# A change to a kernel

A Trainium2 kernel in raw Bass. Each change is traced through the code before it is run; then its result is given, and at the end why.

## The inputs

The reference program's inputs, by name, type and shape:

~~~text
x: float32 [4, 1024, 256]
ctx_1024: float32 [4, 77, 256]
mask_BxS2_bf1: bool [4, 77]
g_xattn: float32 [1]
g_ffn: float32 [1]
L0_xattn_wq_w: float32 [256, 256]
L0_xattn_wq_b: float32 [256]
L0_xattn_wk_w: float32 [256, 256]
L0_xattn_wk_b: float32 [256]
L0_xattn_wv_w: float32 [256, 256]
L0_xattn_wv_b: float32 [256]
L0_xattn_wo_w: float32 [256, 256]
L0_xattn_wo_b: float32 [256]
L0_ffn_wf: float32 [256, 256]
L0_ffn_uf: float32 [256, 256]
L0_ffn_bf: float32 [256]
L0_ffn_wi: float32 [256, 256]
L0_ffn_ui: float32 [256, 256]
L0_ffn_bi: float32 [256]
L0_ffn_wc: float32 [256, 256]
L0_ffn_uc: float32 [256, 256]
L0_ffn_bc: float32 [256]
L0_ffn_wo: float32 [256, 256]
L0_ffn_uo: float32 [256, 256]
L0_ffn_bo: float32 [256]
L0_ffn_in_c: float32 [256]
~~~

## The kernel

This version passes the check below. Parts that the changes do not touch are left out, as marked.

~~~python
from contextlib import ExitStack
import concourse.bass as bass
from concourse import mybir
ALU = mybir.AluOpType
ACT = mybir.ActivationFunctionType
AX = mybir.AxisListType
F32 = mybir.dt.float32
F32R = mybir.dt.float32r
BF16 = mybir.dt.bfloat16
U8 = mybir.dt.uint8
P = 128
B, N, D, H, DH, NK, TOPK = 4, 1024, 256, 16, 16, 77, 64
KD = D // P
T = B * N // P
IT = T // 2
IB = N // (2 * P)
HK = H * NK
DROP = NK - TOPK
HB = 6
HC = P // DH
KC = (HK + P - 1) // P
VW = 3 * (DH + 1)
BIG = 2.0 ** 126
EPS = 1e-5
def chunk_heads(c):
    first = c * P // NK
    return first, (min((c + 1) * P, HK) - 1) // NK - first + 1
def rows(c):
    return min(P, HK - c * P)
def at_least(eng, sem, n, most=None):
    if isinstance(n, int):
        if most is not None:
            n = min(n, most)
        if n <= 0:
            return
    eng.wait_ge(sem, n)
def hold(eng, held, sem, n, most=None):
    if isinstance(n, int):
        at_least(eng, sem, n, most)
        return
    eng.wait_ge(sem, n)
    eng.sem_inc(held, 1)
def pipeline(eng, slot, start, last, begin, end):
    for i in range(start, last):
        for u in range(2):
            slot(i, u)
def own_banks(k):
    return isinstance(k, int) and k == IT - 2
def slot_is(i, n):
    return isinstance(i, int) and i == n
FIRST_HEADS = 12
PART = (2, 2, 0, 1)
SHARE = (4, 3, 1, 1)
def there(t, n=T):
    return not isinstance(t, int) or 0 <= t < n
FIRST, LAST = -3, IT + 1
BEGIN, END = IT + 1, IT + 1
def build(nc, x, ctxT, mask, w_attn, w_ffn, cols, brows, gates, out):
    x_rows = x.rearrange("b n d -> (b n) d")
    out_rows = out.rearrange("b n d -> (b n) d")
    with ExitStack() as stack:
        def sb(name, shape, dt=F32):
            return stack.enter_context(nc.sbuf_tensor(name, shape, dt))
        def ps(name, shape, dt=F32):
            return stack.enter_context(nc.psum_tensor(name, shape, dt))
        def sem(name):
            return stack.enter_context(nc.semaphore(name))
# ... lines 68 to 71 left out
        state_l = sb("state_l", [P, 3, KD, 2 * P], F32R)
        kbd = sb("kbd", [P, B, KD, HC, NK])
        vbd = sb("vbd", [P, B, KC, VW])
        wa = sb("wa", [P, 2, KD, D])
        wfh, wfl = sb("wfh", [P, 8, KD, D], F32R), sb("wfl", [P, 8, KD, D], F32R)
        col = sb("col", [P, 7, KD])
        half = sb("half", [P, 7, KD])
        kbias = sb("kbias", [P, KD])
        brow = sb("brow", [P, 3, D])
        gcol = sb("gcol", [P, 2])
        tg = sb("tg", [P, 2])
# ... lines 83 to 93 left out
        xT = sb("xT", [P, KD, 2, P])
        qT = sb("qT", [P, KD, 2, P])
        neg = sb("neg", [P, 2, H, NK])
        kept = sb("kept", [P, 2, H, NK])
# ... lines 98 to 114 left out
        o += KC * H
        cmask = stage[:, o:o + HC]
        o += HC
        ctx_in = stage[:, o:o + KD * B * NK].rearrange("p (k n) -> p k n", k=KD)
        o += KD * B * NK
# ... lines 120 to 123 left out
        keysT = keysT.rearrange("p (m b n) -> p m b n", m=KD, b=B)
        vals = probT[0:NK, 1, 0:8, :].rearrange("p c n -> p (c n)").rearrange("p (b d) -> p b d", b=B)
        ustate = neg[:].rearrange("p u h n -> p (u h n)")[:, 0:IB * 2 * D]
        ustate = ustate.rearrange("p (j u d) -> p j u d", j=IB, u=2)
        s_ps = ps("s_ps", [P, 3, 512])
        pt_ps = [ps(f"pt_ps{n}", [P, 512]) for n in range(2)]
        c_ps = ps("c_ps", [P, 512])
        o_ps = ps("o_ps", [P, 512])
        g_ps = ps("g_ps", [P, 512])
        w_in, ctx_come, wqo_come, ffn_come = sem("w_in"), sem("ctx_come"), sem("wqo_come"), sem("ffn_come")
        x_in, held = sem("x_in"), sem("held")
        row_set = sem("row_set")
        pool_set, dve_set, act_set = sem("pool_set"), sem("dve_set"), sem("act_set")
        keys_ps, keys_sb, kbd_set = sem("keys_ps"), sem("keys_sb"), sem("kbd_set")
        vals_ps, vals_sb = sem("vals_ps"), sem("vals_sb")
        vrow_ps, vrow_sb = sem("vrow_ps"), sem("vrow_sb")
        ln1_stat, ln1_var, ln1_eps, rstd1 = sem("ln1_stat"), sem("ln1_var"), sem("ln1_eps"), sem("rstd1")
# ... lines 141 to 145 left out
        score_ps, raw_in, neg_in = sem("score_ps"), sem("raw_in"), sem("neg_in")
        min_in, top1_in, left_in, top2_in, top2_cut, kept_in = (
            sem("min_in"), sem("top1_in"), sem("left_in"), sem("top2_in"), sem("top2_cut"), sem("kept_in"))
        mag_in = sem("mag_in")
        probT_ps, probT_in, ctx_ps, rden_in, ctxn_in = (
            sem("probT_ps"), sem("probT_in"), sem("ctx_ps"), sem("rden_in"), sem("ctxn_in"))
        ctxT_ps, ctxT_in, attn_ps, biased, x2_in = (
            sem("ctxT_ps"), sem("ctxT_in"), sem("attn_ps"), sem("biased"), sem("x2_in"))
        yhat_in, yT_ps, yT_in, yTl_in = sem("yhat_in"), sem("yT_ps"), sem("yT_in"), sem("yTl_in")
        f_in, i_in = sem("f_in"), sem("i_in")
        wfh_in, wfl_in, state_h_in, state_l_in = (
            sem("wfh_in"), sem("wfl_in"), sem("state_h_in"), sem("state_l_in"))
        gate_ps, gate_done, old_part, input_part, state_in = (
            sem("gate_ps"), sem("gate_done"), sem("old_part"), sem("input_part"), sem("state_in"))
        u_ps, u_in, sum_in, last_sum_in, h_in, fin_in, stored = (
            sem("u_ps"), sem("u_in"), sem("sum_in"), sem("last_sum_in"), sem("h_in"), sem("fin_in"),
            sem("stored"))
        setup_banks = (o_ps, g_ps, c_ps)
        def gate_bank(k, g):
            if own_banks(k):
                return s_ps[:, g]
            if isinstance(k, int) and k == IT - 1:
                return (g_ps[:], pt_ps[1][:], s_ps[:, 0])[g]
            return g_ps[:]
        def state_bank(j):
            return (g_ps[:], o_ps[:], s_ps[:, 2], s_ps[:, 1])[j]
        block = stack.enter_context(nc.Block())
        @block.sync
        def _(sp):
            sp.dma_start(ctx_in, ctxT.rearrange("(k p) n -> p k n", p=P)).then_inc(ctx_come, 16)
            sp.dma_start(wkv, w_attn[0:2].rearrange("a (k p) n -> p a k n", p=P)).then_inc(ctx_come, 16)
            sp.dma_start(col[:], cols.rearrange("p (a k) -> p a k", k=KD)).then_inc(w_in, 16)
            sp.dma_start(gcol[:], gates).then_inc(w_in, 16)
            def load(i):
                sp.dma_start(xres[:, bass.ds(2 * i, 2), :],
                             x_rows[bass.ds(2 * P * i, 2 * P), :].rearrange("(u p) d -> p u d", p=P)
                             ).then_inc(x_in, 16)
            load(0)
            sp.dma_start(mask8, mask.rearrange("p (b n) -> p b n", b=B)).then_inc(w_in, 16)
            sp.dma_start(brow[:], brows).then_inc(w_in, 16)
            sp.dma_start(wa[:], w_attn[2:4].rearrange("a (k p) n -> p a k n", p=P)).then_inc(wqo_come, 16)
            sp.wait_ge(x_in, 16)
            load(1)
            sp.dma_start(wf, w_ffn.rearrange("a (k p) n -> p a k n", p=P)).then_inc(ffn_come, 16)
            with sp.Fori(2, IT) as i:
                hold(sp, held, x_in, 16 * i)
                load(i)
            with sp.Fori(0, IB) as j:
                for b in range(B):
                    hold(sp, held, fin_in, B * j + b + 1)
                    sp.dma_start(out_rows[bass.ds(2 * P * (IB * b + j), 2 * P), :]
                                 .rearrange("(u p) d -> p u d", p=P),
                                 xres[:, bass.ds(2 * (IB * b + j), 2), :]).then_inc(stored, 16)
            sp.wait_ge(stored, 16 * IT)
        @block.gpsimd
        def _(pool):
            nc.gpsimd.memset(ident[:], 0.0).then_inc(pool_set, 1)
            nc.gpsimd.memset(cmask, 1.0).then_inc(pool_set, 1)
            nc.gpsimd.memset(hmask, 1.0).then_inc(pool_set, 1)
            nc.gpsimd.memset(minus_half[:], -0.5).then_inc(pool_set, 1)
            nc.gpsimd.memset(first_row[:], 0.0).then_inc(row_set, 1)
            pool.wait_ge(row_set, 1)
            nc.gpsimd.memset(first_row[0:1], 1.0).then_inc(row_set, 1)
            pool.wait_ge(pool_set, 4)
            nc.gpsimd.affine_select(out=ident[:], in_=ident[:], compare_op=ALU.not_equal, fill=1.0, base=0,
                                    pattern=[[-1, P]], channel_multiplier=1).then_inc(pool_set, 1)
            nc.gpsimd.affine_select(out=cmask, in_=cmask, compare_op=ALU.is_ge, fill=0.0, base=0,
                                    pattern=[[-DH, HC]], channel_multiplier=1).then_inc(pool_set, 1)
            nc.gpsimd.affine_select(out=hmask, in_=hmask, compare_op=ALU.is_ge, fill=0.0, base=0,
                                    pattern=[[P, KC], [-NK, H]], channel_multiplier=1).then_inc(pool_set, 1)
            pool.wait_ge(pool_set, 7)
            nc.gpsimd.affine_select(out=cmask, in_=cmask, compare_op=ALU.is_ge, fill=0.0, base=DH - 1,
                                    pattern=[[DH, HC]], channel_multiplier=-1).then_inc(pool_set, 1)
            nc.gpsimd.affine_select(out=hmask, in_=hmask, compare_op=ALU.is_ge, fill=0.0, base=NK - 1,
                                    pattern=[[-P, KC], [NK, H]], channel_multiplier=-1).then_inc(pool_set, 1)
            pool.wait_ge(pool_set, 9)
            for c in range(KC):
                h0, nh = chunk_heads(c)
                ones = vbd[:, :, c, :].rearrange("p b (h d) -> p b h d", d=DH + 1)[:, :, 0:nh, DH]
                nc.gpsimd.tensor_copy(ones, hmask[:, c:c + 1, h0:h0 + nh].broadcast_to([P, B, nh])
                                      ).then_inc(pool_set, 1)
            pool.wait_ge(dve_set, 6)
            def inverse_deviation(t, mv, ve, rs, nm, var_in, eps_in, rs_in, rstd, applied):
                hold(pool, held, var_in, t + 1)
                nc.gpsimd.tensor_scalar(ve[:], mv[:, 1:2], EPS, None, ALU.add).then_inc(eps_in, 1)
                at_least(pool, eps_in, t + 1)
                at_least(pool, applied, t)
                nc.gpsimd.tensor_tensor(rs[:], ve[:], minus_half[:], ALU.pow).then_inc(rs_in, 1)
                hold(pool, held, rs_in, t + 1)
                nc.gpsimd.tensor_scalar(nm[:], mv[:, 0:1], rs[:], -1.0, ALU.mult, ALU.mult).then_inc(rstd, 1)
            def slot(i, u):
# ... lines 237 to 249 left out
                if there(t + 1):
                    s, v = t + 1, 1 - u
                    at_least(pool, min_in, s + 1)
                    nc.gpsimd.tensor_tensor(neg[:, v], neg[:, v],
                                            negmin[:, v].rearrange("p (h o) -> p h o", o=1)
                                            .broadcast_to([P, H, NK]), ALU.add).then_inc(neg_in, 1)
                if there(t + 3):
                    s = t + 3
                    hold(pool, held, xhat_in, s + 1)
                    nc.gpsimd.tensor_tensor(xres[:, bass.ds(s, 1), :], xres[:, bass.ds(s, 1), :],
                                            tgbo[:].rearrange("p (o d) -> p o d", o=1), ALU.add
                                            ).then_inc(biased, 1)
                if u == 0 and there(i - 1, IT):
# ... lines 263 to 265 left out
                if u == 1 and slot_is(i, -1):
                    pool.wait_ge(keys_sb, KD)
                    for b in range(1, B):
                        for m in range(KD):
                            nc.gpsimd.tensor_tensor(kbd[:, b, m], keysT[:, m, b:b + 1, :].broadcast_to([P, HC, NK]),
                                                    cmask.rearrange("p (h o) -> p h o", o=1).broadcast_to([P, HC, NK]),
                                                    ALU.mult).then_inc(kbd_set, 1)
                if u == 1 and slot_is(i, 0):
# ... lines 274 to 277 left out
            def input_gate(k):
                hold(pool, held, gate_done, 4 * k + 2)
                nc.gpsimd.tensor_scalar(gate_in[:, 1], gate_in[:, 1], 0.5, 0.5, ALU.mult, ALU.add
                                        ).then_inc(i_in, 1)
            def new_state(k):
# ... lines 283 to 289 left out
                hold(pool, held, input_part, k + 1)
                nc.gpsimd.tensor_tensor(state[:, :, bass.ds((k % IB) * 2 * P, 2 * P)],
                                        gate_in[:, 0].rearrange("p (k n) -> p k n", k=KD),
                                        gate_in[:, 1].rearrange("p (k n) -> p k n", k=KD), ALU.add
                                        ).then_inc(state_in, 1)
            def old_part_of(k):
                hold(pool, held, gate_done, 4 * (k) + 1)
                nc.gpsimd.tensor_scalar(gate_in[:, 0], gate_in[:, 0], 0.5, 0.5, ALU.mult, ALU.add
                                        ).then_inc(f_in, 1)
                hold(pool, held, f_in, k + 1)
                nc.gpsimd.tensor_tensor(gate_in[:, 0].rearrange("p (k n) -> p k n", k=KD),
                                        gate_in[:, 0].rearrange("p (k n) -> p k n", k=KD),
                                        state[:, :, bass.ds(((k) % IB) * 2 * P, 2 * P)], ALU.mult
                                        ).then_inc(old_part, 1)
            def state_low(k):
                hold(pool, held, state_h_in, k + 1)
                nc.gpsimd.tensor_tensor(state_l[:, bass.ds(k % 2, 1)].rearrange("p o k n -> p (o k) n"),
                                        state[:, :, bass.ds((k % IB) * 2 * P, 2 * P)],
                                        state_h[:, bass.ds(k % 2, 1)].bitcast(F32)
                                        .rearrange("p o k n -> p (o k) n"), ALU.subtract
                                        ).then_inc(state_l_in, 1)
            def last_sums(j):
                pool.wait_ge(u_in, j + 1)
                pool.wait_ge(gate_done, 4 * (IB * (B - 1) + j + 1))
                for b in range(SHARE[j], B):
                    nc.gpsimd.tensor_tensor(hpre[:, IB * b + j], hpre[:, IB * b + j], ustate[:, j], ALU.add
                                            ).then_inc(last_sum_in, 1)
            pipeline(pool, slot, FIRST, LAST, BEGIN, END)
            new_state(IT - 2)
            last_sums(1)
            old_part_of(IT - 1)
            input_gate(IT - 1)
            for j in range(2, IB):
                last_sums(j)
        @block.vector
        def _(dve):
            dve.wait_ge(w_in, 64)
            nc.vector.tensor_scalar(kbias[:], col[:, 1], -0.25, None, ALU.mult).then_inc(dve_set, 1)
            nc.vector.tensor_scalar(half[:], col[:], 0.5, None, ALU.mult).then_inc(dve_set, 1)
            nc.vector.tensor_scalar(mbias[:], mask8, -BIG, BIG, ALU.mult, ALU.add).then_inc(dve_set, 1)
            nc.vector.tensor_reduce(anyk[:], mask8, AX.X, ALU.max).then_inc(dve_set, 1)
            dve.wait_ge(dve_set, 4)
            nc.vector.tensor_scalar(escale[:], anyk[:], -1.0, None, ALU.mult).then_inc(dve_set, 1)
            dve.wait_ge(act_set, 1)
            nc.vector.tensor_scalar(tgbo[:], brow[:, 1], tg[:, 0:1], None, ALU.mult).then_inc(dve_set, 1)
            def set_up_keys():
                dve.wait_ge(pool_set, 9)
                dve.wait_ge(keys_sb, KD)
                for m in range(KD):
                    nc.vector.tensor_tensor(kbd[:, 0, m], keysT[:, m, 0:1, :].broadcast_to([P, HC, NK]),
                                            cmask.rearrange("p (h o) -> p h o", o=1).broadcast_to([P, HC, NK]),
                                            ALU.mult).then_inc(kbd_set, 1)
            def set_up_state():
                dve.wait_ge(pool_set, 9)
                nc.vector.tensor_copy(sel.rearrange("k (h n) -> k h n", h=H),
                                      ident[0:NK, 0:NK].rearrange("p (o n) -> p o n", o=1)
                                      .broadcast_to([NK, H, NK])).then_inc(dve_set, 1)
                for j in range(IB):
                    nc.vector.tensor_copy(state[:, :, j * 2 * P:(j + 1) * 2 * P],
                                          col[:, 6, :].rearrange("p (k o) -> p k o", o=1)
                                          .broadcast_to([P, KD, 2 * P])).then_inc(state_in, 1)
                for b in range(0, B, 2):
                    dve.wait_ge(vals_ps, b // 2 + 1)
                    nc.vector.tensor_tensor(vals[:, b:b + 2],
                                            setup_banks[b // 2][0:NK, 0:2 * D].rearrange("p (b d) -> p b d", b=2),
                                            brow[0:NK, 0:1].broadcast_to([NK, 2, D]), ALU.add
                                            ).then_inc(vals_sb, 1)
            def set_up_values(chunks):
                for c in chunks:
                    h0, nh = chunk_heads(c)
                    dve.wait_ge(vrow_ps, c + 1)
                    v_out = vbd[0:rows(c), :, c, :].rearrange("p b (h d) -> p b h d", d=DH + 1)[:, :, 0:nh, 0:DH]
                    v_in = setup_banks[c % 3][0:rows(c), 0:B * nh * DH]
                    nc.vector.tensor_tensor(v_out, v_in.rearrange("p (b h d) -> p b h d", b=B, d=DH),
                                            hmask[0:rows(c), c:c + 1, h0:h0 + nh].rearrange("p o (h d) -> p o h d", d=1)
                                            .broadcast_to([rows(c), B, nh, DH]), ALU.mult).then_inc(vrow_sb, 1)
            def largest(top, u, heads):
                for h in heads:
                    done = nc.vector.max(top[:, h], neg[:, u, h])
                return done
            def take_out(dst, top, u, heads):
                for h in heads:
                    done = nc.vector.match_replace(dst[:, u, h], top[:, h], neg[:, u, h], -BIG)
                return done
            def slot(i, u):
                t = 2 * i + u
                if u == 0 and slot_is(i, IT):
                    state_low(0)
                if there(t):
                    hold(dve, held, neg_in, t + 1)
                    largest(top1, u, range(FIRST_HEADS))
                if there(t - 2):
                    s = t - 2
                    at_least(dve, biased, s + 1)
                    at_least(dve, attn_ps, s + 1)
                    nc.vector.scalar_tensor_tensor(xres[:, bass.ds(s, 1), :],
                                                   o_ps[:, D:2 * D].rearrange("p (o d) -> p o d", o=1),
                                                   tg[:, 0:1], xres[:, bass.ds(s, 1), :], ALU.mult, ALU.add
                                                   ).then_inc(x2_in, 1)
                if there(t):
                    largest(top1, u, range(FIRST_HEADS, H)).then_inc(top1_in, 1)
                if there(t - 2):
                    s = t - 2
                    hold(dve, held, x2_in, s + 1)
                    hold(dve, held, rstd2, s)
                    nc.vector.bn_stats(st2[:], xres[:, bass.ds(s, 1), :]).then_inc(ln2_stat, 1)
                if there(t):
                    hold(dve, held, top1_in, t + 1)
                    take_out(neg, top1, u, range(H - FIRST_HEADS))
                if there(t - 2):
                    hold(dve, held, ln2_stat, t - 1)
                    nc.vector.bn_aggr(mv2[:], st2[:]).then_inc(ln2_var, 1)
                if there(t):
                    take_out(neg, top1, u, range(H - FIRST_HEADS, H)).then_inc(left_in, 1)
                if u == 1 and slot_is(i, -1):
                    set_up_values(range(3))
                if there(t + 1):
                    s, v = t + 1, 1 - u
                    at_least(dve, raw_in, s + 1)
                    nc.vector.tensor_reduce(negmin[:, v], neg[:, v], AX.X, ALU.min, negate=True
                                            ).then_inc(min_in, 1)
                if slot_is(i, -2) and u == 1:
# ... lines 412 to 419 left out
                if u == 0 and slot_is(i, IT):
                    sums(0)
                cv = c_ps[:, 0:H * (DH + 1)].rearrange("p (h d) -> p h d", d=DH + 1)
                if there(t - 1):
                    at_least(dve, ctx_ps, t)
                    nc.vector.reciprocal(rden[:], cv[:, :, DH]).then_inc(rden_in, 1)
                if there(t + 5):
                    s = t + 5
                    hold(dve, held, x_in, 16 * (i + 3 + u))
                    hold(dve, held, rstd1, s)
                    nc.vector.bn_stats(st1[:], xres[:, bass.ds(s, 1), :]).then_inc(ln1_stat, 1)
                if there(t):
                    at_least(dve, top2_in, t + 1)
                    nc.vector.memset(top2[:, :, DROP - 8:8], -BIG).then_inc(top2_cut, 1)
                if there(t - 1):
                    s, v = t - 1, 1 - u
                    at_least(dve, ctxT_ps, s - 1)
                    at_least(dve, rden_in, s + 1)
                    nc.vector.tensor_tensor(ctxn[:, v].rearrange("p (h d) -> p h d", d=DH), cv[:, :, 0:DH],
                                            rden[:].rearrange("p (h o) -> p h o", o=1).broadcast_to([P, H, DH]),
                                            ALU.mult).then_inc(ctxn_in, 1)
                if there(t + 5):
                    hold(dve, held, ln1_stat, t + 6)
                    nc.vector.bn_aggr(mv1[:], st1[:]).then_inc(ln1_var, 1)
                if there(t):
                    at_least(dve, probT_ps, 3 * (t - 1))
# ... lines 446 to 449 left out
            def state_low(j):
                dve.wait_ge(last_h_in, j + 1)
                nc.vector.tensor_tensor(state_l[:, PART[j]], state[:, :, j * 2 * P:(j + 1) * 2 * P],
                                        state_h[:, PART[j]].bitcast(F32), ALU.subtract).then_inc(last_l_in, 1)
            def sums(j):
                dve.wait_ge(u_ps, j + 1)
                dve.wait_ge(kept_in, T)
                nc.vector.tensor_tensor(ustate[:, j], state_bank(j).rearrange("p (u d) -> p u d", u=2),
                                        brow[:, 2:3].broadcast_to([P, 2, D]), ALU.add).then_inc(u_in, 1)
                dve.wait_ge(u_in, j + 1)
                dve.wait_ge(gate_done, 4 * (IB * (B - 1) + j + 1))
                for b in range(SHARE[j]):
                    nc.vector.tensor_tensor(hpre[:, IB * b + j], hpre[:, IB * b + j], ustate[:, j], ALU.add
                                            ).then_inc(sum_in, 1)
            def finish(j):
                for b in range(B):
                    k = IB * b + j
                    dve.wait_ge(h_in, B * j + b + 1)
                    nc.vector.scalar_tensor_tensor(xres[:, 2 * k:2 * k + 2], hpre[:, k], tg[:, 1:2],
                                                   xres[:, 2 * k:2 * k + 2], ALU.mult, ALU.add
                                                   ).then_inc(fin_in, 1)
            pipeline(dve, slot, FIRST, LAST, BEGIN, END)
            state_low(1)
            dve.wait_ge(yT_in, IT)
            nc.vector.tensor_tensor(yTl[:].rearrange("p k u n -> p (k u n)"), pt_ps[0][:],
                                    yTh[:].rearrange("p k u n -> p (k u n)").bitcast(F32), ALU.subtract
                                    ).then_inc(yTl_in, 1)
# ... lines 477 to 480 left out
            dve.wait_ge(i_in, IT)
            nc.vector.tensor_tensor(gate_in[:, 1], gate_in[:, 1], gate_in[:, 2], ALU.mult).then_inc(input_part, 1)
            dve.wait_ge(old_part, IT)
            dve.wait_ge(input_part, IT)
# ... lines 485 to 493 left out
        def _(act):
# ... lines 495 to 501 left out
            def exps(i, u, groups):
                s, v, b = 2 * i + u - 1, 1 - u, i // IB if u == 1 else (i - 1) // IB
                at_least(act, ctx_ps, s - 1)
                for g in groups:
# ... lines 506 to 511 left out
                    else:
                        nc.scalar.activation(probT[:, v, 8], bank[:, 0:P], ACT.Exp,
                                             scale=escale[:, bass.ds(b, 1)])
                        nc.scalar.activation(probT[0:rows(9), v, 9], bank[0:rows(9), P:2 * P], ACT.Exp,
                                             scale=escale[0:rows(9), bass.ds(b, 1)]).then_inc(probT_in, 1)
            def gate(k, g):
                hold(act, held, gate_ps, 4 * k + g + 1)
# ... lines 519 to 531 left out
            def state_high(k):
                hold(act, held, state_in, k + 1)
                hold(act, held, gate_ps, 4 * (k - 2) + 3)
                nc.scalar.activation(state_h[:, bass.ds(k % 2, 1)].rearrange("p o k n -> p (o k) n"),
                                     state[:, :, bass.ds((k % IB) * 2 * P, 2 * P)], ACT.Copy
                                     ).then_inc(state_h_in, 1)
            def tanhs(j):
                for b in range(B):
                    if b < SHARE[j]:
                        act.wait_ge(sum_in, sum(SHARE[:j]) + b + 1)
                    else:
                        act.wait_ge(last_sum_in, B * j - sum(SHARE[:j + 1]) + b + 1)
                    nc.scalar.activation(hpre[:, IB * b + j], hpre[:, IB * b + j], ACT.Tanh).then_inc(h_in, 1)
            def slot(i, u):
                t = 2 * i + u
# ... lines 547 to 642 left out
            def last_high(j):
                act.wait_ge(state_in, IT + j + 1)
                if j == 1:
                    act.wait_ge(u_ps, 1)
                elif j == 2:
                    act.wait_ge(gate_ps, 4 * (IT - 2) + 3)
                elif j == 3:
                    act.wait_ge(last_parts, 1)
                nc.scalar.activation(state_h[:, PART[j]], state[:, :, j * 2 * P:(j + 1) * 2 * P], ACT.Copy
                                     ).then_inc(last_h_in, 1)
# ... lines 653 to 658 left out
            tanhs(1)
            act.wait_ge(state_in, IB + IT - 1)
            gate(IT - 1, 0)
            gate(IT - 1, 1)
            gate(IT - 1, 2)
            last_high(3)
            gate(IT - 1, 3)
            for j in range(2, IB):
                tanhs(j)
        @block.tensor
        def _(pe):
            mm = nc.tensor.matmul
            pe.wait_ge(ctx_come, 32)
            for m in range(KD):
                for k in range(KD):
                    last = mm(pt_ps[m][:, 0:B * NK], wkv[:, 0, k, m * P:(m + 1) * P], ctx_in[:, k],
                              start=(k == 0), stop=(k == KD - 1))
                last.then_inc(keys_ps, 1)
            for b in range(B):
                for k in range(KD):
                    last = mm(setup_banks[b // 2][0:NK, b % 2 * D:(b % 2 + 1) * D],
                              ctx_in[:, k, b * NK:(b + 1) * NK], wkv[:, 1, k, :],
                              start=(k == 0), stop=(k == KD - 1))
                if b % 2:
                    last.then_inc(vals_ps, 1)
            pe.wait_ge(keys_sb, KD)
            pe.wait_ge(pool_set, 9)
            pe.wait_ge(row_set, 2)
            def set_up_values():
                pe.wait_ge(dve_set, 7)
                pe.wait_ge(vals_sb, B // 2)
                for c in range(KC):
                    h0, nh = chunk_heads(c)
                    if c >= 3:
                        pe.wait_ge(vrow_sb, c - 2)
                    mm(setup_banks[c % 3][0:rows(c), 0:B * nh * DH], sel[:, c * P:c * P + rows(c)],
                       vals[:, :, h0 * DH:(h0 + nh) * DH], start=True, stop=True).then_inc(vrow_ps, 1)
            def transposes(s, u, groups):
                for g in groups:
                    at_least(pe, probT_in, 3 * s + (g == 2))
                    for c in range(4 * g, min(4 * g + 4, KC)):
                        last = nc.tensor.transpose(pt_ps[(u + g) % 2][0:rows(c), (c % 4) * P:(c % 4 + 1) * P],
                                                   kept[:, 1 - u].rearrange("p h n -> p (h n)")
                                                   [:, c * P:c * P + rows(c)], ident[:])
                    last.then_inc(probT_ps, 1)
            def of_state(k, g, m):
                return [(w[:, 2 * g + 1, kk, m * P:(m + 1) * P],
                         part[:, bass.ds(k % 2, 1), kk].rearrange("p o n -> p (o n)"))
                        for w, part in ((wfh, state_h), (wfh, state_l), (wfl, state_h)) for kk in range(KD)]
            def of_input(g, m, factors):
                return [(w[:, 2 * g, kk, m * P:(m + 1) * P], part[:, kk].rearrange("p u n -> p (u n)"))
                        for w, part in factors for kk in range(KD)]
            with_high, with_low = ((wfh, yTh), (wfl, yTh)), ((wfh, yTl),)
            def gate(k, g, chunks):
                for m in chunks:
                    dst = gate_bank(k, g)[:, m * 2 * P:(m + 1) * 2 * P]
                    products(dst, of_state(k, g, m) + of_input(g, m, with_high), stop=False)
                    if g == 0 and m == 0:
                        at_least(pe, yTl_in, k + 1)
                    done = products(dst, of_input(g, m, with_low), start=False)
                if chunks[-1] == KD - 1:
                    done.then_inc(gate_ps, 1)
            def products(dst, terms, start=True, stop=True, **checks):
                for n, (a, b) in enumerate(terms):
                    last = mm(dst, a, b, start=start and n == 0, stop=stop and n == len(terms) - 1, **checks)
                return last
            def turn_yhat(k):
                at_least(pe, yhat_in, 2 * k + 2)
                for uu in range(2):
                    for m in range(KD):
                        last = nc.tensor.transpose(pt_ps[0][:, m * 2 * P + uu * P:m * 2 * P + (uu + 1) * P],
                                                   yhat[:, uu, m * P:(m + 1) * P], ident[:])
                last.then_inc(yT_ps, 1)
            def out_input():
                for uu in range(2):
                    last = products(c_ps[:, uu * D:(uu + 1) * D],
                                    [(part[:, kk, uu], w[:, 6, kk, :]) for kk in range(KD)
                                     for w, part in ((wfh, yTh), (wfh, yTl), (wfl, yTh))])
                last.then_inc(gate_ps, 1)
            def out_state(j):
                pe.wait_ge(last_l_in, j + 1)
                if j == 0:
                    pe.wait_ge(gate_done, 4 * (IT - 3) + 3)
                elif j == 1:
                    pe.wait_ge(x2_in, T)
                else:
                    pe.wait_ge(gate_done, 4 * (IT - 2) + 3)
                for uu in range(2):
                    last = products(state_bank(j)[:, uu * D:(uu + 1) * D],
                                    [(part[:, PART[j], kk, uu * P:(uu + 1) * P], w[:, 7, kk, :]) for kk in range(KD)
                                     for w, part in ((wfh, state_h), (wfh, state_l), (wfl, state_h))])
                last.then_inc(u_ps, 1)
            def masks(i, v):
                at_least(pe, raw_in, 2 * i + 2 + v)
                for a in range(3):
                    n = min(HB, H - HB * a)
                    mm(s_ps[:, a, 0:n * NK], first_row[:],
                       mbias[:, bass.ds((i + 1) // IB, 1), :].broadcast_to([P, n, NK]), start=True, stop=True)
            def scores(i, v):
                at_least(pe, q_in, i + 2)
                for h0, h1 in ((0, HB), (HB, HC), (HC, 2 * HB), (2 * HB, H)):
                    m = h0 // HC
                    o = h0 % HB if h0 < 2 * HB else 0
                    last = mm(s_ps[:, h0 // HB, o * NK:(o + h1 - h0) * NK], qT[:, m, v],
                              kbd[:, bass.ds((i + 1) // IB, 1), m, h0 - m * HC:h1 - m * HC, :]
                              .rearrange("p b h n -> p (b h n)"), start=False, stop=True,
                              skip_group_check=True)
                last.then_inc(score_ps, 1)
            def slot(i, u):
                t = 2 * i + u
                k = i - 2
                if u == 0 and there(t + 1):
                    scores(i - 1, 1)
                if u == 0 and slot_is(i, IT):
                    out_state(0)
                if there(t + 3):
                    s = t + 3
                    at_least(pe, xhat_in, s + 1)
                    at_least(pe, probT_in, 3 * (t - 1), 3 * T)
                    at_least(pe, yT_in, k + u, IT)
                    at_least(pe, xT_in, s - 1)
                    for m in range(KD):
                        last = nc.tensor.transpose(pt_ps[1 - u][:, m * P:(m + 1) * P],
                                                   xhat[:, 1 - u, m * P:(m + 1) * P], ident[:])
                    last.then_inc(xT_ps, 1)
                if u == 1 and there(t + 1):
                    if slot_is(i, -1):
                        pe.wait_ge(kbd_set, KD)
                        pe.wait_ge(dve_set, 5)
                    if not (isinstance(i, int) and (i + 1) // IB == 0):
                        at_least(pe, kbd_set, KD * B)
                    masks(i, 0)
                    scores(i, 0)
                if u == 1 and slot_is(i, -1):
                    set_up_values()
                if there(t - 1):
                    at_least(pe, mag_in, t)
                    if u == 0:
                        at_least(pe, yT_in, k + 1, IT)
                    transposes(t - 1, u, (0,))
                if there(k, IT):
                    if u == 0:
                        at_least(pe, yT_in, k + 1)
                        at_least(pe, wfl_in, 8)
                        at_least(pe, state_l_in, k + 1)
                        if own_banks(k):
                            pe.wait_ge(raw_in, T)
                        else:
                            at_least(pe, gate_done, 4 * k - 1)
                        gate(k, 0, (0,))
                    else:
                        if not own_banks(k):
                            at_least(pe, gate_done, 4 * k + 1)
                        gate(k, 1, (0, 1))
                if there(t - 1):
                    at_least(pe, xT_in, t + 4, T)
                    transposes(t - 1, u, (1, 2))
                if there(t - 1):
                    s, v = t - 1, 1 - u
                    b = i // IB if u == 1 else (i - 1) // IB
                    at_least(pe, ctxn_in, s)
                    if u == 1:
                        at_least(pe, q_in, i + 2, IT)
                    else:
                        at_least(pe, gate_done, 4 * k)
                    for c in range(KC):
                        h0, nh = chunk_heads(c)
                        if c % 4 == 0:
                            at_least(pe, probT_in, 3 * s + c // 4 + 1)
                        last = mm(c_ps[:, h0 * (DH + 1):(h0 + nh) * (DH + 1)], probT[0:rows(c), v, c],
                                  vbd[0:rows(c), bass.ds(b, 1), c, 0:nh * (DH + 1)]
                                  .rearrange("p b n -> p (b n)"),
                                  start=(c == 0), stop=(c == KC - 1), skip_group_check=True)
                    last.then_inc(ctx_ps, 1)
                if there(k, IT):
                    if u == 0:
                        gate(k, 0, (1,))
                    else:
                        if not own_banks(k):
                            at_least(pe, gate_done, 4 * k + 2)
                        gate(k, 2, (0, 1))
                if there(t - 1):
                    s, v = t - 1, 1 - u
                    at_least(pe, x2_in, s)
                    at_least(pe, ctxn_in, s + 1)
                    for m in range(KD):
                        last = nc.tensor.transpose(o_ps[:, m * P:(m + 1) * P], ctxn[:, v, m * P:(m + 1) * P],
                                                   ident[:])
                    last.then_inc(ctxT_ps, 1)
                if u == 0 and there(i + 1, IT):
                    at_least(pe, xT_in, 2 * i + 4)
                    at_least(pe, ctxn_in, t, T)
                    at_least(pe, gate_done, 4 * k)
                    if slot_is(i, -1):
                        pe.wait_ge(wqo_come, 16)
                    if slot_is(i, 0):
                        pe.wait_ge(vrow_sb, KC)
                    for m in range(KD):
                        for kk in range(KD):
                            last = mm(c_ps[:, m * 2 * P:(m + 1) * 2 * P], wa[:, 0, kk, m * P:(m + 1) * P],
                                      xT[:, kk].rearrange("p u n -> p (u n)"), start=(kk == 0),
                                      stop=(kk == KD - 1))
                    last.then_inc(q_ps, 1)
                if u == 1 and there(t + 2):
                    masks(i, 1)
                if u == 1 and there(k + 1, IT) and not slot_is(i, IT):
                    at_least(pe, probT_in, 3 * t, 3 * T)
                    at_least(pe, xT_in, t + 4, T)
                    turn_yhat(k + 1)
                if there(t - 1):
                    s, v = t - 1, 1 - u
                    at_least(pe, ctxT_in, s + 1)
                    for m in range(KD):
                        last = mm(o_ps[:, D:2 * D], ctxnT[:, v, m], wa[:, 1, m, :], start=(m == 0),
                                  stop=(m == KD - 1))
                    last.then_inc(attn_ps, 1)
                if u == 1 and there(k, IT):
                    at_least(pe, ctxn_in, t, T)
                    at_least(pe, q_in, i + 2, IT)
                    out_input()
            pipeline(pe, slot, FIRST, LAST, BEGIN, END)
            last_k = IT - 1
            pe.wait_ge(probT_in, 3 * T)
            pe.wait_ge(yT_in, last_k)
            turn_yhat(last_k)
            out_state(1)
            pe.wait_ge(state_l_in, IT)
            pe.wait_ge(u_in, 1)
            for g in range(3):
                for m in range(KD):
                    done = products(gate_bank(last_k, g)[:, m * 2 * P:(m + 1) * 2 * P],
                                    of_state(last_k, g, m), start=(m == 0), stop=False,
                                    skip_group_check=True)
            done.then_inc(last_parts, 1)
            pe.wait_ge(yT_in, IT)
            for g in range(3):
# ... lines 895 to 898 left out
                for m in range(KD):
                    done = products(gate_bank(last_k, g)[:, m * 2 * P:(m + 1) * 2 * P],
                                    of_input(g, m, with_low), start=False, skip_group_check=True)
                done.then_inc(gate_ps, 1)
            out_state(2)
            pe.wait_ge(gate_done, 4 * last_k)
            out_input()
            out_state(3)
def kernel(**inputs):
# ... lines 908 to 911 left out
    def get(name):
        return _np.asarray(inputs[name])
    def tr(name):
        return get(name).T
    cols = ["L0_xattn_wq_b", "L0_xattn_wk_b", "L0_ffn_bf", "L0_ffn_bi", "L0_ffn_bc", "L0_ffn_bo", "L0_ffn_in_c"]
    arrays = {
        "x": get("x"),
        "ctxT": get("ctx_1024")[:, ::-1].transpose(2, 0, 1).reshape(256, 4 * 77),
        "mask": _np.broadcast_to(get("mask_BxS2_bf1").view(_np.uint8)[:, ::-1].reshape(1, -1), (128, 4 * 77)),
        "w_attn": _np.stack([tr(f"L0_xattn_w{n}_w") for n in "kvqo"]),
        "w_ffn": _np.stack([tr(f"L0_ffn_{m}{n}") for n in "fico" for m in "wu"]),
        "cols": _np.stack([get(n) for n in cols]).reshape(7, 2, 128).transpose(2, 0, 1).reshape(128, 14),
        "brows": _np.broadcast_to(_np.stack([get("L0_xattn_wv_b"), get("L0_xattn_wo_b"), get("L0_ffn_bo")]), (128, 3, 256)),
        "gates": _np.broadcast_to(_np.concatenate([get("g_xattn"), get("g_ffn")]), (128, 2)),
    }
    arrays = {f"{n}_dram": _np.ascontiguousarray(a) for n, a in arrays.items()}
    nc = _bacc.Bacc("TRN2", target_bir_lowering=False, num_devices=1)
    args = [nc.dram_tensor(n, a.shape, _mybir.dt.from_np(a.dtype), kind="ExternalInput").ap()
            for n, a in arrays.items()]
    out = nc.dram_tensor("out_dram", (4, 1024, 256), _mybir.dt.float32, kind="ExternalOutput").ap()
# ... lines 932 to 935 left out
~~~

## The check

Each version is built for the chip and then run in the instruction-level simulator with its race detector on. The run must end, and the outputs must be finite and agree with the reference within bounds. A version can fail by a data race, a semaphore race, a deadlock, NaN or inf, wrong values, a read of memory that it has not written, or a refusal by the build. The simulator fills memory that was never written with NaN and refuses most reads of bytes that still belong to an earlier tile.

## Change 1, to the kernel above

~~~diff
--- before.py
+++ after.py
@@ -17,6 +17,8 @@
 HK = H * NK
 DROP = NK - TOPK
 HB = 6
+SCORE_TILES = ((0, P, 1, 2, 4, 2, 0), (0, 64, 0, 0, 4, 0, 0), (64, P, 0, 4, 4, 1, 0), (0, 64, 1, 0, 2, 0, 4), (64, P, 1, 6, 2, 1, 4))
+HEAD_RUNS = ((0, 4, 0), (4, 2, 8), (6, 4, 4), (10, 2, 14), (12, 4, 10))
 HC = P // DH
 KC = (HK + P - 1) // P
 VW = 3 * (DH + 1)
@@ -183,7 +185,12 @@
             load(0)
             sp.dma_start(mask8, mask.rearrange("p (b n) -> p b n", b=B)).then_inc(w_in, 16)
             sp.dma_start(brow[:], brows).then_inc(w_in, 16)
-            sp.dma_start(wa[:], w_attn[2:4].rearrange("a (k p) n -> p a k n", p=P)).then_inc(wqo_come, 16)
+            sp.dma_start(wa[:, 0], w_attn[2].rearrange("(k p) n -> p k n", p=P)).then_inc(wqo_come, 16)
+            for at, n, first in HEAD_RUNS:
+                for h in range(at, at + n, 2):
+                    row, k = h % HC * DH, h // HC
+                    sp.dma_start(wa[row:row + 2 * DH, 1, k, :],
+                                 w_attn[3, (first + h - at) * DH:(first + h - at + 2) * DH, :]).then_inc(wqo_come, 16)
             sp.wait_ge(x_in, 16)
             load(1)
             sp.dma_start(wf, w_ffn.rearrange("a (k p) n -> p a k n", p=P)).then_inc(ffn_come, 16)
@@ -350,10 +357,13 @@
                                           .broadcast_to([P, KD, 2 * P])).then_inc(state_in, 1)
                 for b in range(0, B, 2):
                     dve.wait_ge(vals_ps, b // 2 + 1)
-                    nc.vector.tensor_tensor(vals[:, b:b + 2],
-                                            setup_banks[b // 2][0:NK, 0:2 * D].rearrange("p (b d) -> p b d", b=2),
-                                            brow[0:NK, 0:1].broadcast_to([NK, 2, D]), ALU.add
-                                            ).then_inc(vals_sb, 1)
+                    for at, n, first in HEAD_RUNS:
+                        done = nc.vector.tensor_tensor(
+                            vals[:, b:b + 2, at * DH:(at + n) * DH],
+                            setup_banks[b // 2][0:NK, 0:2 * D].rearrange("p (b d) -> p b d", b=2)
+                            [:, :, first * DH:(first + n) * DH],
+                            brow[0:NK, 0:1, first * DH:(first + n) * DH].broadcast_to([NK, 2, n * DH]), ALU.add)
+                    done.then_inc(vals_sb, 1)
             def set_up_values(chunks):
                 for c in chunks:
                     h0, nh = chunk_heads(c)
@@ -756,11 +766,9 @@
                        mbias[:, bass.ds((i + 1) // IB, 1), :].broadcast_to([P, n, NK]), start=True, stop=True)
             def scores(i, v):
                 at_least(pe, q_in, i + 2)
-                for h0, h1 in ((0, HB), (HB, HC), (HC, 2 * HB), (2 * HB, H)):
-                    m = h0 // HC
-                    o = h0 % HB if h0 < 2 * HB else 0
-                    last = mm(s_ps[:, h0 // HB, o * NK:(o + h1 - h0) * NK], qT[:, m, v],
-                              kbd[:, bass.ds((i + 1) // IB, 1), m, h0 - m * HC:h1 - m * HC, :]
+                for r0, r1, m, h0, n, a, o in SCORE_TILES:
+                    last = mm(s_ps[:, a, o * NK:(o + n) * NK], qT[r0:r1, m, v],
+                              kbd[r0:r1, bass.ds((i + 1) // IB, 1), m, h0:h0 + n, :]
                               .rearrange("p b h n -> p (b h n)"), start=False, stop=True,
                               skip_group_check=True)
                 last.then_inc(score_ps, 1)
@@ -850,7 +858,7 @@
                     at_least(pe, ctxn_in, t, T)
                     at_least(pe, gate_done, 4 * k)
                     if slot_is(i, -1):
-                        pe.wait_ge(wqo_come, 16)
+                        pe.wait_ge(wqo_come, 16 + 16 * H // 2)
                     if slot_is(i, 0):
                         pe.wait_ge(vrow_sb, KC)
                     for m in range(KD):
~~~

### Trace

1. The diff, hunk by hunk.
   - Constants: `SCORE_TILES`, read as (r0, r1, m, h0, n, a, o), and `HEAD_RUNS`, read as (at, n, first).
   - SP: one load of `wa` becomes one load of `wa[:, 0]` plus a load per pair of heads into `wa[row:row+32, 1, k, :]`, all on `wqo_come`.
   - DVE `set_up_state`: each bias add into `vals` becomes five adds by head run. Only the last increments `vals_sb`.
   - PE `scores`: four full-height matmuls become five, four of them on 64 rows, into `s_ps` banks 0 to 2.
   - PE wait: `wqo_come` goes from 16 to `16 + 16 * H // 2`.

2. Constants. `SCORE_TILES` uses `P`, bound above it. Global heads are 8m + h0 onward.
   - Tile 1: m=1, local 2..5, heads 10..13, bank 2 at 0.
   - Tile 2: heads 0..3, bank 0 at 0.
   - Tile 3: heads 4..7, bank 1 at 0.
   - Tile 4: m=1, local 0..1, heads 8, 9, bank 0 at 4.
   - Tile 5: m=1, local 6..7, heads 14, 15, bank 1 at 4.

   With six heads per bank, the slot order is 0 1 2 3 8 9 | 4 5 6 7 14 15 | 10 11 12 13. `HEAD_RUNS` gives at 0: 0..3; at 4: 8, 9; at 6: 4..7; at 10: 14, 15; at 12: 10..13. The two tables agree, and every head appears once.

3. Output-weight loads. The inner loop visits h = 0, 2; 4; 6, 8; 10; 12, 14, which is eight DMAs.
   - h=4: row 64, k=0, source rows from head 8.
   - h=6: row 96, k=0, head 4.
   - h=8: row 0, k=1, head 6.
   - h=14: row 96, k=1, head 12.

   Destination [32, 256] matches source [32, 256], and the eight blocks fill 128 rows for both k. No run crosses a k boundary inside a pair, because pairs start even. `w_attn` is stacked in the order "kvqo", so index 2 is q and 3 is o. `wa[:, 0]` is [P, 2, 256], as is its rearranged source. `tr` leaves input channels on rows, so permuting rows permutes the heads of the contraction.

4. Does the wait cover nine DMAs? `16 + 16 * H // 2` parses as 16 + (256 // 2) = 144. The SP increments total 16 + 8·16 = 144, so only full completion of all nine can meet it. The DMA completions may come in any order, but the Trainium skill's DMA page says partial counts say nothing about which bytes landed; here no partial count is used. The wait sits before the first q matmul (slot i = -1), while the first `attn_ps` matmul needs t - 1 ≥ 0 and is later on PE. So both halves of `wa` are written before use. Nothing waits on these loads before SP goes on to `load(1)`, so no wait cycle is formed.

5. The `vals` adds. For b = 0 and 2, the source is `setup_banks[b // 2]` reshaped to [77, 2, 256], then columns first·16 to (first+n)·16. The output slice is at·16 to (at+n)·16, and `brow` is sliced by the same `first`, so each bias follows its head. Shapes are [77, 2, 64] or [77, 2, 32] on all three operands. There is one PSUM input and one SBUF input, both starting at partition 0, which is legal for VectorE. `dve.wait_ge(w_in, 64)` has already covered `brow`.

   Is an increment on the fifth add enough for PE? The five adds sit on one DVE queue. The Trainium skill's PSUM page calls that queue strict FIFO and says an engine-attached update fires on completion; the VectorE page says a next op does not start until the pipe empties, though it warns that this is no visibility fence to a reader with no semaphore. PE does wait, `pe.wait_ge(vals_sb, B // 2)`, on the increment of the last op, by which time the other four are through. The runs have disjoint outputs and no add reads another's output. The total remains 2, matching B // 2.

6. Does the value path stay in slot order? `set_up_values` takes `vals[:, :, h0 * DH:(h0 + nh) * DH]` by slot head and masks with `hmask`, built on positions h·77. Chunks of `kept` count slot positions too. `ctxn` is thus in slot order, and step 3 places `wo` rows in that order. Keys keep their channel order, with q and k biases per channel, so no permutation is due there. The mask is the same for every head. The left-out ACT evacuation of `s_ps` could only disagree if it treated heads differently; the lines are not printed.

7. The score tiles: do 64 rows hold all nonzero keys? `cmask` keeps rows 16h to 16h+15 for local head h.
   - Local 0..3 use rows 0..63: tile 2.
   - Local 4..7 use rows 64..127: tile 3.
   - Local 0..1 use rows 0..31, inside 0..63: tile 4.
   - Local 6..7 use rows 96..127, inside 64..127: tile 5.
   - Local 2..5 span rows 32..95, so tile 1 takes all 128.

   The dropped rows were zeros, so the sums do not change in value beyond rounding. `qT` and `kbd` start on the same partition, 0 or 64, which are allowed row positions on the TensorE page. N is 308 or 154, below 512.

8. Accumulation onto the masks. `masks` writes 462, 462 and 308 columns with `start=True`. Tiles 2 and 4 cover bank 0 as 0..307 and 308..461, tiles 3 and 5 do the same in bank 1, and tile 1 covers 0..307 of bank 2. Each column is masked once and then added to once, with no `start` in between.

9. Can row tiles collide in one bank? The PSUM page warns that two TensorE writes from different row tiles of one tiling mode into one bank and quadrant raise an error. Rows 0..63 write only bank 0 (tiles 2, 4) and rows 64..127 only bank 1 (tiles 3, 5). Could a mask matmul overlap a half tile? `first_row[:]` spans all 128 rows, so it shares rows with each half and is no separate row tile. Tile 1, also full height, stands between the masks and the first half tile and uses bank 2. The suspicion closes on the a column of `SCORE_TILES`.

10. Does `score_ps` on tile 5 cover tiles 1 to 4? The TensorE page states that matmuls, tiled ones included, complete in program order, so the last one suffices. The next writer of `s_ps` is `masks`, behind `at_least(pe, raw_in, 2 * i + 2 + v)`. For i=-1, v=0 that count is 0 and the banks are fresh; for v=1 it is 1, after tile 0 is read. Counts per call stay one.

11. Weighing. The riskiest new access is a half-height score write sharing a bank with the opposite half, closed by `(64, P, 0, 4, 4, 1, 0)` and its fellows, which keep each half in its own bank. The permutation and the 144 count both close. What remains is the unseen ACT evacuation and the builder's handling of fp32 row tiles, neither of which shows a fault. The forecast is a pass.

Verdict before the run: it passes the check (chance of passing: 88 in 100).

### Result

The version passed the check. It also gave the right result on a Trainium2 chip.

## Why change 1 passed

A near version failed with a data race:

~~~text
PsumBankConflict: PSUM bank conflict (core 0): PE WRITE(s_ps) and the earlier PE WRITE(s_ps) both use PSUM bank 1, partitions 0-31, and nothing orders them: the earlier instruction is PE instruction #27 and engine PE is only synchronized with PE instructions through #20. PSUM collision: two Tensor Engine matmuls from different row tiles (stationary operands at SBUF partitions 64 and 0, tiling mode 64x128) write the same PSUM bank quadrant (partitions 0-127 and 0-127) without ordering. The PE array runs different row tiles of one tiling mode concurrently; on trn2 this is NRT error 1004 (PSUM_COLLISION) at 4 or more fp32 columns per matmul and silently wrong sums at 1-2 columns.
[cut]
~~~

From that version to this one:

~~~diff
--- before.py
+++ after.py
@@ -18,6 +18,6 @@
 DROP = NK - TOPK
 HB = 6
-SCORE_TILES = ((0, 0, 0, 4, 0, 0), (64, 0, 4, 4, 1, 0), (0, 1, 0, 2, 0, 4), (64, 1, 4, 4, 2, 0), (0, 1, 2, 2, 1, 4))
-HEAD_RUNS = ((0, 4, 0), (4, 2, 8), (6, 4, 4), (10, 2, 10), (12, 4, 12))
+SCORE_TILES = ((0, P, 1, 2, 4, 2, 0), (0, 64, 0, 0, 4, 0, 0), (64, P, 0, 4, 4, 1, 0), (0, 64, 1, 0, 2, 0, 4), (64, P, 1, 6, 2, 1, 4))
+HEAD_RUNS = ((0, 4, 0), (4, 2, 8), (6, 4, 4), (10, 2, 14), (12, 4, 10))
 HC = P // DH
 KC = (HK + P - 1) // P
@@ -767,7 +767,7 @@
             def scores(i, v):
                 at_least(pe, q_in, i + 2)
-                for r0, m, h0, n, a, o in SCORE_TILES:
-                    last = mm(s_ps[:, a, o * NK:(o + n) * NK], qT[r0:r0 + P // 2, m, v],
-                              kbd[r0:r0 + P // 2, bass.ds((i + 1) // IB, 1), m, h0:h0 + n, :]
+                for r0, r1, m, h0, n, a, o in SCORE_TILES:
+                    last = mm(s_ps[:, a, o * NK:(o + n) * NK], qT[r0:r1, m, v],
+                              kbd[r0:r1, bass.ds((i + 1) // IB, 1), m, h0:h0 + n, :]
                               .rearrange("p b h n -> p (b h n)"), start=False, stop=True,
                               skip_group_check=True)
~~~

The most delicate place is the row tiling of `scores`: half-height matmuls, which the PE array may run concurrently, share `s_ps` banks. The Trainium skill's PSUM page states the rule: different row tiles must not access one PSUM bank at the same time, and software has to order them. The message applies the same rule.

In this version rows 0 to 63 write only bank 0 (`(0, 64, 0, 0, 4, 0, 0)` and `(0, 64, 1, 0, 2, 0, 4)`). Rows 64 to 127 write only bank 1 (`(64, P, 0, 4, 4, 1, 0)` and `(64, P, 1, 6, 2, 1, 4)`). Heads 10 to 13, whose channels fill rows 32 to 95 of the second half of D, take one full-height matmul into bank 2, alone there among the score tiles.

The near version put heads 4 to 7 into bank 1 from row 64 with `(64, 0, 4, 4, 1, 0)`, and heads 10 and 11 into the same bank from row 0 with `(0, 1, 2, 2, 1, 4)`. Nothing orders those two PE writes. The message reports bank 1 and stationary operands at partitions 64 and 0; these two tiles are the only entries of the near `SCORE_TILES` in bank 1, one from each of those partitions, so they are the pair. The new table fills bank 1 with heads 14 and 15 instead, and `HEAD_RUNS` follows with `(10, 2, 14), (12, 4, 10)`.

The trace in hindsight. Step 9 decided it: it applied the rule on row tiles and checked the bank column of `SCORE_TILES`. Steps 2 to 4 recount correctly: slot order 0 1 2 3 8 9, 4 5 6 7 14 15, 10 11 12 13, and 16 + 8·16 = 144.

Step 6 rested on the left-out evacuation by ACT. Step 9's remark that a full-height mask "is no separate row tile" is an inference that no printed skill line states. The passing check and the right result on the chip support both in these runs, and settle step 11's doubt about "the builder's handling of fp32 row tiles" here.

To carry over. When a matmul is cut into row tiles, list for each PSUM bank the operand start partitions of all the partial-height matmuls that write it, and check that unordered ones from different row tiles of one tiling mode never share a bank and quadrant; if heads are reordered to achieve this, check that values and output weights follow the same order.
